# Ordering of the four beta-row reductions on the Vector engine in the weight-folding stage, and their place in the Vector instruction stream

A Trainium2 kernel in raw Bass, reviewed for correctness before it was run.

## The reference

~~~python
import numpy as np
import jax
import jax.numpy as jnp
def _softmax(x, axis=-1):
    return jax.nn.softmax(x, axis=axis)
def _gelu(x):
    return jax.nn.gelu(x, approximate=True)
def _silu(x):
    return jax.nn.silu(x)
def _sigmoid(x):
    return jax.nn.sigmoid(x)
def _layernorm(x, axis=-1, eps=1e-05):
    m = jnp.mean(x, axis=axis, keepdims=True)
    v = jnp.var(x, axis=axis, keepdims=True)
    return (x - m) / jnp.sqrt(v + eps)
def _scatter_add(tgt, idx, src, axis=0):
    return tgt.at[idx].add(src)
def _segment_sum(src, seg, n):
    return jax.ops.segment_sum(src, seg, n)
kernel_name = 'mk_recurrent_d1_jaxref_r4_894da2'
def setup_inputs(seed: int=0):
    np.random.seed(seed)
    _w = jnp.asarray
    def _L0_attn_setup():
        import jax, jax.numpy as jnp
        import numpy as np
        HIDDEN = 512
        KEY = 512
        EPS = 1e-05
        key = jax.random.key(seed)
        k1, k2, k3 = jax.random.split(key, 3)
        B, S = (4, 512)
        x = jax.random.normal(k1, (B, S, HIDDEN), dtype=jnp.float32)
        bq = 1.0 / np.sqrt(HIDDEN)
        qkv = jax.random.uniform(k2, (HIDDEN, KEY * 3), minval=-bq, maxval=bq, dtype=jnp.float32)
        bo = 1.0 / np.sqrt(KEY)
        o_proj = jax.random.uniform(k3, (KEY, HIDDEN), minval=-bo, maxval=bo, dtype=jnp.float32)
        gamma = jnp.ones((HIDDEN,), dtype=jnp.float32)
        beta = jnp.zeros((HIDDEN,), dtype=jnp.float32)
        return {'x': x, 'qkv': qkv, 'o_proj': o_proj, 'gamma': gamma, 'beta': beta}
    _L0_attn_in = _L0_attn_setup()
    def _L0_ffn_setup():
        import jax, jax.numpy as jnp
        import numpy as np
        from jax import lax
        E = 8
        K = 2
        D = 512
        H = 352
        NS = 2
        B, T = (2, 512)
        EPS = 1e-20
        HS = H * NS
        def _silu(v):
            return v * jax.nn.sigmoid(v)
        key = jax.random.key(seed)
        ks = jax.random.split(key, 8)
        s = 0.02
        return {'x': jax.random.normal(ks[0], (B, T, D), jnp.float32), 'router_w': jax.random.normal(ks[1], (E, D), jnp.float32) * 0.006, 'wg': jax.random.normal(ks[2], (E, D, H), jnp.float32) * s, 'wu': jax.random.normal(ks[3], (E, D, H), jnp.float32) * s, 'wd': jax.random.normal(ks[4], (E, H, D), jnp.float32) * s, 'sg': jax.random.normal(ks[5], (D, HS), jnp.float32) * s, 'su': jax.random.normal(ks[6], (D, HS), jnp.float32) * s, 'sd': jax.random.normal(ks[7], (HS, D), jnp.float32) * s}
    _L0_ffn_in = _L0_ffn_setup()
    _d = {'L0_attn_x': _L0_attn_in['x'], 'L0_attn_qkv': _L0_attn_in['qkv'], 'L0_attn_o_proj': _L0_attn_in['o_proj'], 'L0_attn_gamma': _L0_attn_in['gamma'], 'L0_attn_beta': _L0_attn_in['beta'], 'L0_ffn_router_w': _L0_ffn_in['router_w'], 'L0_ffn_wg': _L0_ffn_in['wg'], 'L0_ffn_wu': _L0_ffn_in['wu'], 'L0_ffn_wd': _L0_ffn_in['wd'], 'L0_ffn_sg': _L0_ffn_in['sg'], 'L0_ffn_su': _L0_ffn_in['su'], 'L0_ffn_sd': _L0_ffn_in['sd']}
    _x0 = _d['L0_attn_x']
    _d['L0_attn_x'] = jax.random.normal(jax.random.fold_in(jax.random.key(seed), 1), (4, 1024, 512), dtype=_x0.dtype)
    del _x0
    return _d
def reference(L0_attn_x, L0_attn_qkv, L0_attn_o_proj, L0_attn_gamma, L0_attn_beta, L0_ffn_router_w, L0_ffn_wg, L0_ffn_wu, L0_ffn_wd, L0_ffn_sg, L0_ffn_su, L0_ffn_sd):
    def _L0_attn_ref(x, qkv, o_proj, gamma, beta):
        import jax, jax.numpy as jnp
        import numpy as np
        HIDDEN = 512
        KEY = 512
        EPS = 1e-05
        residual = x
        mu = jnp.mean(x, axis=-1, keepdims=True)
        var = jnp.mean((x - mu) ** 2, axis=-1, keepdims=True)
        x_norm = (x - mu) / jnp.sqrt(var + EPS) * gamma + beta
        q = x_norm @ qkv[:, :KEY]
        k = x_norm @ qkv[:, KEY:2 * KEY]
        v = x_norm @ qkv[:, 2 * KEY:]
        scale = 1.0 / jnp.sqrt(jnp.float32(KEY))
        scores = jnp.einsum('bsk,btk->bst', q, k) * scale
        S_len = x.shape[1]
        causal = jnp.tril(jnp.ones((S_len, S_len), dtype=bool))
        scores = jnp.where(causal[None], scores, -jnp.inf)
        attn = jax.nn.softmax(scores, axis=-1)
        out = attn @ v
        out = out @ o_proj
        return out + residual
    def _L0_ffn_ref(x, router_w, wg, wu, wd, sg, su, sd):
        import jax, jax.numpy as jnp
        import numpy as np
        from jax import lax
        E = 8
        K = 2
        D = 512
        H = 352
        NS = 2
        B, T = (2, 512)
        EPS = 1e-20
        HS = H * NS
        def _silu(v):
            return v * jax.nn.sigmoid(v)
        b, t, d = x.shape
        xf = x.reshape(b * t, d)
        n = xf.shape[0]
        gates = jax.nn.softmax(xf @ router_w.T, axis=-1)
        topv, topi = lax.top_k(gates, K)
        masked = jnp.zeros_like(gates).at[jnp.arange(n)[:, None], topi].set(topv)
        masked = masked / (masked.sum(axis=-1, keepdims=True) + EPS)
        def step(acc, p):
            wg_e, wu_e, wd_e, g_e = p
            y = _silu(xf @ wg_e) * (xf @ wu_e) @ wd_e
            return (acc + y * g_e[:, None], None)
        routed, _ = lax.scan(step, jnp.zeros_like(xf), (wg, wu, wd, masked.T))
        shared = _silu(xf @ sg) * (xf @ su) @ sd
        return (routed + shared).reshape(b, t, d)
    x = L0_attn_x
    xn = _layernorm(x, axis=-1)
    s = _L0_attn_ref(xn, L0_attn_qkv, L0_attn_o_proj, L0_attn_gamma, L0_attn_beta)
    g = _silu(_L0_ffn_ref(xn, L0_ffn_router_w, L0_ffn_wg, L0_ffn_wu, L0_ffn_wd, L0_ffn_sg, L0_ffn_su, L0_ffn_sd))
    x = x + s * g
    return x
_drawn_inputs = setup_inputs
def setup_inputs(seed=0):
    import zlib
    import numpy as np
    out = dict(_drawn_inputs(seed))
    spreads = {'L0_attn_gamma': (1.0, 0.6), 'L0_attn_beta': (0.0, 0.8)}
    factors = {'L0_attn_qkv': 8.0,
     'L0_attn_o_proj': 8.0,
     'L0_ffn_router_w': 4.543,
     'L0_ffn_wg': 3.986,
     'L0_ffn_wu': 3.902,
     'L0_ffn_wd': 3.905}
    for name, (base, spread) in spreads.items():
        noise = np.random.default_rng([zlib.crc32(name.encode()), seed]).standard_normal(out[name].shape)
        drawn = base * np.exp(spread * noise) if base else spread * noise
        out[name] = jnp.asarray(drawn.astype(out[name].dtype))
    for name, factor in factors.items():
        out[name] = (out[name] * factor).astype(out[name].dtype)
    return out
~~~

## The kernel before

This version failed with a data race:

~~~text
RaceCondition: Single-core race (core 0)
WRITE(arena) without proper synchronization with prior op WRITE(arena) which is DVE instruction #20, but this WRITE is only synchronized with DVE instructions through #18.
Prior Instruction I-6993 : DVE TENSOR_TENSOR_REDUCE wait:S[o_beta_loaded]>=32 out=[dt.float32@arena_set+32516:[[52056, 128], [1, 512]], dt.float32@arena_set+33036:[[52056, 128], [1, 1]]] in=[dt.float32@pair0_set:[[1024, 128], [1, 512]], dt.float32@arena_set+32004:[[52056, 128], [1, 512]], 0, 16] isa_opcode=174 verify=True op_name=TENSOR_TENSOR_REDUCE rd1_en=True subdim=0 shape=CustomDveShape.TTSS imm2=0.0 row=1 perf_max=0 stateful=False 
Current Instruction I-6995 : DVE TENSOR_TENSOR_REDUCE wait:S[o_beta_loaded]>=32 out=[dt.float32@arena_set+32516:[[52056, 128], [1, 512]], dt.float32@arena_set+33037:[[52056, 128], [1, 1]]] in=[dt.float32@pair0_set+512:[[1024, 128], [1, 512]], dt.float32@arena_set+32004:[[52056, 128], [1, 512]], 0, 16] isa_opcode=174 verify=True op_name=TENSOR_TENSOR_REDUCE rd1_en=True subdim=0 shape=CustomDveShape.TTSS imm2=0.0 row=1 perf_max=0 stateful=False 
~~~

Parts that the change does not touch are left out, as marked.

~~~python
from contextlib import ExitStack
import concourse.bass as bass
from concourse import mybir
F32, F16 = mybir.dt.float32, mybir.dt.float16
I32, U32 = mybir.dt.int32, mybir.dt.uint32
ALU = mybir.AluOpType
ACT = mybir.ActivationFunctionType
AX = mybir.AxisListType.X
P = 128
S_XN = 64.0
S_W = 256.0
S_H = 16.0
S_QKVO = 64.0
S_FOLD = 16.0
S_Q = 4.0
LN_P = 6.931471805599453
EPS_LN = 1e-5
EPS_GATE = 1e-20
def mixture_attention_kernel(nc, x, qkv, o_proj, gamma, beta, router_w, wg, wu, wd, sg, su, sd, out):
    B, S, D = x.shape
    E, _, H = wg.shape
    N = B * S
    KC = D // P
    NT = N // P
    HC = -(-H // P)
    HP = HC * P
    HR = H - (HC - 1) * P
    NS = sg.shape[1] // H
    SLOT_TILES = 2 * NT + E - 1
    X_FLAT = x.rearrange("b s d -> (b s) d")
    OUT_FLAT = out.rearrange("b s d -> (b s) d")
    ROW = 2 * D + 16
    xn_rows = nc.dram_tensor("xn_rows", [N, ROW], F16, kind="Internal").ap()
    bias_row = nc.dram_tensor("bias_row", [D], F32, kind="Internal").ap()
    shared_rows = nc.dram_tensor("shared_rows", [N, D], F32, kind="Internal").ap()
    slot_rows = nc.dram_tensor("slot_rows", [SLOT_TILES * P, D], F32, kind="Internal").ap()
    folded = nc.dram_tensor("folded", [P, 2 * KC * 2 * D], F16, kind="Internal").ap()
    with ExitStack() as ctx:
        def sb(name, shape, dt):
            return ctx.enter_context(nc.sbuf_tensor(name, shape, dt))
        def sem(name):
            return ctx.enter_context(nc.semaphore(name))
# ... lines 43 to 50 left out
        wide = [ctx.enter_context(nc.psum_tensor(f"pair{i}", [P, 1024], F32)) for i in range(2)]
        banks = [wide[i // 2][:, (i % 2) * 512:(i % 2 + 1) * 512] for i in range(4)]
        banks += [ctx.enter_context(nc.psum_tensor(f"bank{i}", [P, 512], F32)) for i in range(4, 8)]
# ... lines 54 to 124 left out
        UNIT_SCALE = 1.0 / (S_XN * S_W)
        H_SCALE = S_H / (S_XN * S_W)
        Y_SCALE = 1.0 / (S_H * S_W)
        Q_SCALE = S_Q / (S_FOLD * S_XN)
        def router_part(part):
            return shared_in[:, 0, :, part, H:H + E]
        DEFERRED = (5, 9, 13, 17, 21, 25)
        USUAL = [n for n in range(NT) if n not in DEFERRED]
        LATE = len(USUAL)
# ... lines 134 to 168 left out
        IN_SPLITS = 2 * NS
# ... lines 170 to 178 left out
        NORM_CONSTS = 9
# ... lines 180 to 183 left out
        def stats(dve, t):
# ... lines 185 to 192 left out
            nc.vector.tensor_copy(mean[:, t:t + 1], mean_var[:, u, 0:1]).then_inc(stats_step, 1)
        def normalise(dve, t):
            u = t % 2
            v, s = nc.vector, root_seed[:, u, :]
# ... lines 197 to 231 left out
        PARTS = ((0, 0), (0, 1), (1, 0))
        def fold_programs():
# ... lines 234 to 259 left out
            S_AB = 16.0
# ... lines 261 to 273 left out
            small_step = sem("fold_small_step")
            ab_done = sem("ab_done")
            uw_done = sem("uw_done")
            bias_made = sem("bias_made")
# ... lines 278 to 296 left out
                if kind == "split_v":
                    return w_qkv[:, n, 2 * D:3 * D]
                if kind == "split_o":
                    return w_o[:, n, :]
                return banks[bank_of[on_pe.index(groups[g])]][:, :]
            def sync(sp):
                q_rows = qkv.rearrange("(c p) n -> p c n", p=P)
                for n in range(KC):
                    cols = slice(n * P, (n + 1) * P)
                    sp.dma_start(w_qkv[:, :, cols], q_rows[:, :, cols]).then_inc(q_loaded[n], 16)
                for i in range(2):
                    cols = slice(D + i * D // 2, D + (i + 1) * D // 2)
                    sp.dma_start(w_qkv[:, :, cols], q_rows[:, :, cols]).then_inc(k_loaded[i], 16)
                sp.dma_start(xb[0], X_FLAT[0:P, :]).then_inc(x_loaded[0], 16)
                for i in range(2):
                    rows = slice(i * KC // 2, (i + 1) * KC // 2)
                    sp.dma_start(w_qkv[:, rows, 2 * D:3 * D], q_rows[:, rows, 2 * D:3 * D]).then_inc(v_loaded[i], 16)
                sp.dma_start(beta_rows, beta.partition_broadcast(P)).then_inc(rest_loaded, 16)
                sp.dma_start(w_o, o_proj.rearrange("(c p) n -> p c n", p=P)).then_inc(rest_loaded, 16)
                sp.dma_start(xb[1], X_FLAT[P:2 * P, :]).then_inc(x_loaded[1], 16)
                def load_in(n):
                    b, m = n // 2, n % 2
                    raw, w = ((raw_gate, sg), (raw_up, su))[m]
                    sp.dma_start(raw[:, :, b * H:(b + 1) * H],
                                 w.rearrange("(c p) n -> p c n", p=P)[:, :, b * H:(b + 1) * H]
                                 ).then_inc(shared_in_loaded[n], 16)
                load_in(0)
                for k in range(KC):
                    sp.wait_ge(lo_done, made("split_v", 2, k))
                    sp.dma_start_transpose(v_turned[:, :, :, k * P:(k + 1) * P].rearrange("p s c t -> p (s c) t"),
                                           v_split[:, k].rearrange("p s n -> p (s n)")).then_inc(v_moved[k // 2], 16)
                for n in range(1, 2 * NS):
                    load_in(n)
                for b in range(NS):
                    rows, whole = sd[b * H:(b + 1) * H, :], (HC - 1) * P
                    sp.dma_start(raw_down[:, b, 0:HC - 1, :], rows[0:whole, :].rearrange("(c p) n -> p c n", p=P)
                                 ).then_inc(shared_down_loaded[b], 16)
                    sp.dma_start(raw_down[0:HR, b, HC - 1, :], rows[whole:H, :]).then_inc(shared_down_loaded[b], 16)
                for t in range(2):
                    turn_x16(sp, t)
                for t in range(2):
                    store_x16(sp, t)
            def sync_stores(sp):
                for m in range(2):
                    sp.wait_ge(lo_done, made("product", m, KC - 1))
                    sp.dma_start(folded[:, m * KC * 2 * D:(m + 1) * KC * 2 * D],
                                 fold[:, m].rearrange("p c s d -> p (c s d)")).then_inc(fold_stored, 16)
                sp.wait_ge(bias_made, 2)
                sp.dma_start(bias_row.rearrange("(c p) -> p c", p=P), bias_v[:, :],
                             allow_slow_non_contiguous=True).then_inc(bias_stored, 16)
            def gpsimd(pool):
                pool.memset(ident, 0.0).then_inc(zeroed, 1)
                pool.wait_ge(zeroed, 1)
                pool.affine_select(out=ident, in_=ident, compare_op=ALU.not_equal, fill=1.0, base=0,
                                   pattern=[[-1, P]], channel_multiplier=1).then_inc(ident_ready, 1)
                if HR < P:
                    pool.wait_ge(ident_ready, 1)
                    pool.memset(shared_down[HR:P, :, HC - 1], 0.0).then_inc(zeroed, 1)
                    pool.wait_ge(zeroed, 2)
                set_ = [0]
                for to, value in ((minus_half[:, :], -0.5),
                                  (var_slope[:, 0:1], 1.0), (var_slope[:, 1:2], (1.0 + EPS_LN) / (S_XN * S_XN)),
                                  (var_floor[:, 0:1], EPS_LN), (var_floor[:, 1:2], EPS_LN * EPS_LN / (S_XN * S_XN)),
                                  (unit_scales[:, 0:1], UNIT_SCALE * S_XN), (unit_scales[:, 1:2], H_SCALE * S_XN),
                                  (x16[0][:, 2 * D:ROW], 0.0), (x16[1][:, 2 * D:ROW], 0.0)):
                    pool.memset(to, value).then_inc(norm_consts, 1)
                    set_[0] += 1
                    pool.wait_ge(norm_consts, set_[0])
                assert set_[0] == NORM_CONSTS
                for t in range(2):
                    seed(pool, t, t)
                    x_low(pool, t)
            def tensor(pe):
                def turn(m, n):
                    pe.wait_ge(q_loaded[n] if m == 0 else k_loaded[n // 2], 16)
                    for k in range(KC):
                        last = pe.transpose(banks[m * KC + n][:, k * P:(k + 1) * P],
                                            w_qkv[:, k, m * D + n * P:m * D + (n + 1) * P], ident)
                    last.then_inc(group_done, 1)
                def turn_small():
                    pe.wait_ge(small_loaded, 48)
                    pe.wait_ge(lo_done, made("turn", 1, 1))
                    for c in range(KC):
                        pe.transpose(small[:, c * E:(c + 1) * E], rw[0:E, c * P:(c + 1) * P], ident[0:E, 0:E])
                    pe.transpose(small[:, KC * E:KC * E + 2 * KC], affine_rows[0:2 * KC, :],
                                 ident[0:2 * KC, 0:2 * KC]).then_inc(small_turned, 1)
                def product(m, n):
                    bank = banks[bank_of[on_pe.index(("product", m, n))]]
                    q = m * KC + n
                    if m == 1:
                        pe.wait_ge(v_moved[n // 2], 32)
                    if KC - 1 <= q < 2 * KC - 1:
                        pe.wait_ge(ab_done, q - KC + 2)
                    if q == 2 * KC - 1:
                        pe.wait_ge(lo_done, made("product", 0, 0))
                    for c in range(KC):
                        if n == 0:
                            pe.wait_ge(lo_done, made("turn", 1, c) if m == 0 else made("split_o", 0, c))
                        for i, (a, b) in enumerate(PARTS):
                            left, right = ((turned[:, 0, c, a], turned[:, 1, c, b]) if m == 0 else
                                           (v_turned[:, a, c], o_split[:, c, b]))
                            last = pe.matmul(bank[:, :], left[:, n * P:(n + 1) * P], right,
                                             start=(c == 0 and i == 0), stop=(c == KC - 1 and i == 2))
                    last.then_inc(group_done, 1)
                def beta_products():
                    pe.wait_ge(small_step, 3)
                    pe.wait_ge(lo_done, made("split_v", 2, KC - 1))
                    for n in range(KC):
                        at, cols = ab_at + 2 * n, slice(n * P, (n + 1) * P)
                        for k in range(KC):
                            pe.matmul(small[:, at:at + 2], v_split[:, k, 0, cols], beta_hi[:, k, :],
                                      start=(k == 0), stop=False)
                            last = pe.matmul(small[:, at:at + 1], v_split[:, k, 1, cols], beta_hi[:, k, 0:1],
                                             start=False, stop=(k == KC - 1))
                    last.then_inc(ab_done, 1)
                def bias_folds():
                    pe.wait_ge(small_step, 7)
                    for side, weights in enumerate((turned[:, 1], o_split)):
                        for n in range(KC):
                            at = uw_at + (side * KC + n) * 2
                            cols = slice(n * P, (n + 1) * P)
                            for c in range(KC):
                                pe.matmul(small[:, at:at + 2], weights[:, c, 0, cols], ab_hi[:, side, c, :],
                                          start=(c == 0), stop=False)
                                last = pe.matmul(small[:, at:at + 1], weights[:, c, 1, cols], ab_hi[:, side, c, 0:1],
                                                 start=False, stop=(c == KC - 1))
                    last.then_inc(uw_done, 1)
                pe.wait_ge(ident_ready, 1)
                for m in range(2):
                    for n in range(KC):
                        turn(m, n)
                for n in range(KC):
                    product(0, n)
                    if n == 0:
                        turn_small()
                for n in range(KC):
                    if n == KC - 1:
                        bias_folds()
                    product(1, n)
                    if n == 0:
                        beta_products()
            def banks_free(pe, b):
                pe.wait_ge(lo_done, made("product", 1, 0) if b == 0 else made("product", 1, 2))
            def scalar(act):
                act.dma_start(rw[0:E, :], router_w).then_inc(small_loaded, 16)
                act.dma_start(affine_rows[0:KC, :], gamma.rearrange("(c p) -> c p", p=P)).then_inc(small_loaded, 16)
                act.dma_start(affine_rows[KC:2 * KC, :], beta.rearrange("(c p) -> c p", p=P)).then_inc(small_loaded, 16)
                def high(kind, m, n):
                    g = groups.index((kind, m, n))
                    if kind == "split_v":
                        act.wait_ge(v_loaded[n // 2], 16)
                    elif kind == "split_o":
                        act.wait_ge(rest_loaded, 32)
                    else:
                        act.wait_ge(group_done, on_pe.index(groups[g]) + 1)
                    to, scale = group_target(g)
                    if (kind, m, n) == ("product", 0, 0):
                        act.wait_ge(affine_kept, 4)
                    nc.scalar.activation(to[:, 0, :], group_source(g), ACT.Copy, scale=scale).then_inc(hi_done, 1)
                def keep_small():
                    act.wait_ge(small_turned, 1)
                    nc.scalar.activation(router_part(0), rw_in, ACT.Copy, scale=S_W).then_inc(affine_kept, 1)
                    nc.scalar.activation(affine[:, :, :], affine_in, ACT.Copy).then_inc(affine_kept, 1)
                    nc.scalar.activation(gamma_fold, affine_in[:, 0, :], ACT.Copy, scale=S_FOLD / (S_QKVO * S_QKVO)
                                         ).then_inc(affine_kept, 1)
                    nc.scalar.activation(gamma_q[:, :], affine_in[:, 0, :], ACT.Copy, scale=Q_SCALE
                                         ).then_inc(affine_kept, 1)
                for m in range(2):
                    for n in range(KC):
                        high("turn", m, n)
                for k in range(KC):
                    high("split_v", 2, k)
                keep_small()
                high("product", 0, 0)
                for k in range(KC):
                    high("split_o", 0, k)
                act.wait_ge(xn_ready, 1)
                keep_x_high(0)
                for n in range(1, KC):
                    high("product", 0, n)
                high("product", 1, 0)
                split_hi(act, 0)
                split_hi(act, 1)
                act.wait_ge(xn_ready, 2)
                keep_x_high(1)
                high("product", 1, 1)
                high("product", 1, 2)
                split_hi(act, 2)
                high("product", 1, 3)
                split_hi(act, 3)
            def vector(dve):
                v = nc.vector
                def low(kind, m, n):
                    g = groups.index((kind, m, n))
                    dve.wait_ge(hi_done, g + 1)
                    to, scale = group_target(g)
                    v.scalar_tensor_tensor(to[:, 1, :], group_source(g), scale, to[:, 0, :],
                                           ALU.mult, ALU.subtract).then_inc(lo_done, 1)
                def beta_row(n):
                    dve.wait_ge(rest_loaded, 32)
                    v.tensor_tensor_reduce(weighed, banks[n][:, :], beta_rows, S_AB, 0.0, ALU.mult, ALU.add,
                                           accum_out=ab[:, 0, n:n + 1]).then_inc(ab_done, 1)
                def split_small():
                    dve.wait_ge(affine_kept, 4)
                    v.scalar_tensor_tensor(router_part(1), rw_in, S_W, router_part(0), ALU.mult, ALU.subtract
                                           ).then_inc(small_step, 1)
                    v.tensor_scalar(beta_hi[:, :, 0], affine[:, 1, :], S_AB, None, ALU.mult).then_inc(small_step, 1)
                    dve.wait_ge(small_step, 2)
                    v.scalar_tensor_tensor(beta_hi[:, :, 1], affine[:, 1, :], S_AB, beta_hi[:, :, 0],
                                           ALU.mult, ALU.subtract).then_inc(small_step, 1)
                def split_ab():
                    dve.wait_ge(ab_done, KC + 1)
                    v.tensor_reduce(ab_sum, ab_in, AX, ALU.add).then_inc(small_step, 1)
                    dve.wait_ge(small_step, 4)
                    v.tensor_scalar(ab[:, 1, :], ab_sum, 1.0 / S_QKVO, None, ALU.mult).then_inc(small_step, 1)
                    dve.wait_ge(small_step, 5)
                    v.tensor_copy(ab_hi[:, :, :, 0], ab).then_inc(small_step, 1)
                    dve.wait_ge(small_step, 6)
                    v.tensor_tensor(ab_hi[:, :, :, 1], ab, ab_hi[:, :, :, 0], ALU.subtract).then_inc(small_step, 1)
                def keep_bias():
                    dve.wait_ge(uw_done, 1)
                    v.tensor_reduce(uw.rearrange("p a c -> p (a c)"),
                                    small[:, uw_at:uw_at + 4 * KC].rearrange("p (n s) -> p n s", s=2),
                                    AX, ALU.add).then_inc(small_step, 1)
                    dve.wait_ge(small_step, 8)
                    v.scalar_tensor_tensor(bias_q[:, :], uw[:, 0, :], S_Q / (S_AB * S_QKVO),
                                           affine[:, 0, :], ALU.mult, ALU.mult).then_inc(bias_made, 1)
                    v.tensor_scalar(bias_v[:, :], uw[:, 1, :], S_Q / (S_AB * S_QKVO), None, ALU.mult
                                    ).then_inc(bias_made, 1)
                for m in range(2):
                    for n in range(KC):
                        low("turn", m, n)
                stats(dve, 0)
                for k in range(KC):
                    low("split_v", 2, k)
                split_small()
                beta_row(0)
                beta_row(1)
                normalise(dve, 0)
                low("product", 0, 0)
                for k in range(KC):
                    low("split_o", 0, k)
                beta_row(2)
                low("product", 0, 1)
                beta_row(3)
                low("product", 0, 2)
                stats(dve, 1)
                low("product", 0, 3)
                low("product", 1, 0)
                split_ab()
                split_lo(dve, 0)
                normalise(dve, 1)
                split_lo(dve, 1)
                low("product", 1, 1)
                low("product", 1, 2)
                split_lo(dve, 2)
                low("product", 1, 3)
                split_lo(dve, 3)
                keep_bias()
            return sync, sync_stores, gpsimd, tensor, banks_free, scalar, vector
        def gate_up(pe, xt, weights, g_bank, u_bank, g_width=H, u_at=H):
            for c in range(KC):
                for i, (a, b) in enumerate(PARTS):
                    for bank, col, width in ((g_bank, 0, g_width), (u_bank, u_at, H)):
                        last = pe.matmul(bank[:, 0:width], xt[:, a, c, :], weights(c, b, col, width),
                                         start=(c == 0 and i == 0), stop=(c == KC - 1 and i == 2))
            return last
        def down(pe, ht, weights, bank, start, stop):
            for c in range(HC):
                for i, (a, b) in enumerate(PARTS):
                    last = pe.matmul(bank[:, :], ht[:, a, c, :], weights(c, b),
                                     start=(start and c == 0 and i == 0), stop=(stop and c == HC - 1 and i == 2))
            return last
        def chunked(bank, chunks):
            return bank[:, 0:chunks * P].rearrange("p (c t) -> p c t", c=chunks)
        gate_tables = []
        exp_done = sem("exp_done")
        gate_step = sem("gate_step")
        gates_made = sem("gates_made")
        shared_stored = sem("shared_rows_stored")
        HALF = 512
        TH, NH = HALF // P, S // HALF
        QT = S // P
        early_at = xb_at + D * 4 + 64
        x2t_first, end4 = carve_ring(early_at, NH, [2, KC, HALF], F16)
        attn_fold, end4 = carve(end4, [2, KC, 2, D], F16)
        bias_rows, end4 = carve(end4, [D], F32)
        x2t_second, at4 = carve_ring(0, NH, [2, KC, HALF], F16)
        x2t = [x2t_first, x2t_second]
        fold_loaded = sem("fold_loaded")
        bias_loaded = sem("bias_loaded")
        slot_rows_stored = [sem("slot_y_stored0"), sem("slot_y_stored1")]
        x2_turned = [sem("x2_turned0"), sem("x2_turned1")]
        def turn_x2(sp, t):
            b, h, j = t // QT, t % QT // TH, t % TH
            sp.dma_start_transpose(x2t[b % 2][h][:, :, :, j * P:(j + 1) * P].rearrange("p s c t -> p (s c) t"),
                                   xn_rows[t * P:(t + 1) * P, 0:2 * D]).then_inc(x2_turned[t % 2], 16)
        gate_steps = [0]
        def gate_link(dve, ins):
            gate_steps[0] += 1
            ins.then_inc(gate_step, 1)
            dve.wait_ge(gate_step, gate_steps[0])
        def make_gates(dve):
            v = nc.vector
            rest, g1, g2, e2, z = gate_tables
            dve.wait_ge(exp_done, 2)
            gate_link(dve, v.tensor_reduce(z, rest, AX, ALU.add))
            gate_link(dve, v.reciprocal(g1, z))
            gate_link(dve, v.tensor_tensor(g2, g1, e2, ALU.mult))
            gate_link(dve, v.scalar_tensor_tensor(z, g1, EPS_GATE, g2, ALU.add, ALU.add))
            gate_link(dve, v.reciprocal(z, z))
            gate_link(dve, v.tensor_tensor(gate[:, 0, :], g1, z, ALU.mult))
            gate_link(dve, v.tensor_tensor(gate[:, 1, :], g2, z, ALU.mult))
            gate_link(dve, v.tensor_scalar(rstd[:, :], kept[:, :, 0], S_Q, None, ALU.mult))
            v.scalar_tensor_tensor(shift[:, :], mean[:, :], -1.0, rstd[:, :], ALU.mult, ALU.mult).then_inc(gates_made, 1)
        def expert_stages(fold):
            fold_sync, fold_stores, fold_gpsimd, fold_tensor, fold_banks_free, fold_scalar, fold_vector = fold
            assert NT == KC * E and KC == 4 and HC == 3 and NS == 2
            g_banks, u_banks = (banks[0], banks[2]), (banks[1], banks[3])
            y_bank, logit_bank = (banks[4], banks[6]), (banks[5], banks[7])
            rank_bank, count_bank, token_bank = banks[5], banks[7], banks[5]
            late_logits_done = sem("late_logits_done")
            late_logits_kept = sem("late_logits_kept")
            logits_kept = sem("logits_kept")
            late_turned = [sem("late_turned0"), sem("late_turned1")]
            gu_done = sem("gu_done")
            silu_done = sem("silu_done")
            h_ready = sem("h_ready")
            h_hi = sem("h_hi")
            h_lo = sem("h_lo")
            h_turned = [sem("h_turned0"), sem("h_turned1")]
            y_done = sem("y_done")
            y_ready = sem("y_ready")
            y_stored = shared_stored
            pads = sem("stage1_pads")
            down_padded = sem("down_padded")
            in_loaded = [sem("in_loaded0"), sem("in_loaded1")]
            in_hi = sem("in_hi")
            in_lo = sem("in_lo")
            down_loaded = sem("down_loaded")
            down_hi = sem("down_hi")
            down_lo = sem("down_lo")
            def routed_in(s):
                return range(USUAL[s] + 1, USUAL[s + 1] + 1) if s + 1 < LATE else ()
            def normal_in(s):
                return routed_in(s + 1)
            def rows_used(n):
                return 2 * USUAL.index(n) + 2
            SPLIT_STEPS = LATE - 2
            assert SPLIT_STEPS >= E * HC
            FULL = [s for s in range(SPLIT_STEPS) if len(normal_in(s)) < 2]
            def in_chunks(s):
                if s not in FULL:
                    return ()
                i, n = FULL.index(s), len(FULL)
                return range(i * E * KC // n, (i + 1) * E * KC // n)
            def down_chunks(s):
                return (s,) if s < E * HC else ()
            def down_rows(r):
                return P if r < HC - 1 else HR
            def w_in_part(i, part):
                return w_in[:, i // KC, i % KC, part, :]
            def w_down_part(i, part):
                return w_down[0:down_rows(i % HC), i // HC, i % HC, part, :]
            W = SLOT_TILES
            RING = 3
            PARTS_HOT = 4
            TG = NT // PARTS_HOT
            def tables_at(at, end, *kinds):
                made = []
                for shape, dt in kinds:
                    v, at = carve(at, shape, dt)
                    made.append(v)
                assert at <= end
                return made, at
            xb_size, in_size = D * 4, 2 * H * 4
            by_token, per_tile = ([NT, E], F32), ([NT], F32)
            (rest, cand, pick0, pick1), _ = tables_at(spare_at, spare_end, *[by_token] * 4)
            (tile_counts, running), _ = tables_at(xb_at, xb_at + xb_size, ([E, NT], F32), ([E, NT], F32))
            (both16, place, top0, top1, first_of, e2, z, g1, g2), _ = tables_at(
                in_stage_at, in_stage_at + in_size, ([NT, E], F16), by_token, *[per_tile] * 7)
            (slot_f, slot_hi, slot_lo, slot_hi_i, slot_lo_i, tiles_f, tiles_cum, base_slot, tiles_i, hot_tile2
             ), _ = tables_at(in_stage_at + in_size, in_stage_at + 2 * in_size, *[([2, NT], F32)] * 3,
                              *[([2, NT], I32)] * 2, *[([E], F32)] * 3, ([E], I32), ([TG, W], F16))
            (hot_tile0, hot_tile1), _ = tables_at(spare_at + NT * E * 4, spare_end, *[([TG, W], F16)] * 2)
            (segment, before, ones16), _ = tables_at(xb_at + xb_size, xb_at + 2 * xb_size, ([E, NT], F32), ([P], F16), ([P], F16))
            (column_e, expert_f), _ = tables_at(xb_at, xb_at + xb_size, ([W, E], F16), ([W], F32))
            hot_tile = (hot_tile0, hot_tile1, hot_tile2)
            hot_lane = [tables_at(at, at + xb_size, ([TG, P], F16))[0][0]
                        for at in (xb_at + xb_size, routed_end, routed_end + xb_size)]
            pick, top = (pick0, pick1), (top0, top1)
            gate_tables.extend((rest, g1, g2, e2, z))
            consts = sem("routing_consts")
            ones_set = sem("ones_set")
            step = sem("routing_step")
            exp_asked = sem("exp_asked")
            hot_used = sem("hot_used")
            picks_ready = sem("picks_ready")
            ranks_done = sem("ranks_done")
            lane_ready = sem("hot_lane_ready")
            hot_ready = sem("hot_tile_ready")
            experts_named = sem("experts_named")
            tokens_named = sem("tokens_named")
            CONSTS = 8
            steps = [0]
            def link(dve, ins):
                steps[0] += 1
                ins.then_inc(step, 1)
                dve.wait_ge(step, steps[0])
            def over_experts(v):
                return v.unsqueeze(2).to_broadcast([P, v.shape[1], E])
            def pick_best(dve, c):
                v = nc.vector
                if c == 0:
                    dve.wait_ge(gu_done, rows_used(NT - 3))
                    dve.wait_ge(consts, CONSTS)
                    dve.wait_ge(logits_kept, LATE)
                    dve.wait_ge(late_logits_kept, len(DEFERRED))
                src = logits[:, :, :] if c == 0 else rest
                link(dve, v.tensor_reduce(top[c], src, AX, ALU.max))
                link(dve, v.tensor_tensor(cand, src, over_experts(top[c]), ALU.is_equal))
                link(dve, v.tensor_tensor(cand, cand, rev[:].unsqueeze(1).to_broadcast([P, NT, E]), ALU.mult))
                link(dve, v.tensor_reduce(first_of, cand, AX, ALU.max))
                link(dve, v.tensor_tensor(pick[c], cand, over_experts(first_of), ALU.is_equal))
                if c == 0:
                    link(dve, v.scalar_tensor_tensor(rest.rearrange("p t e -> p (t e)"),
                                                pick[0].rearrange("p t e -> p (t e)"), -3e38,
                                                logits[:, :, :].rearrange("p t e -> p (t e)"),
                                                ALU.mult, ALU.add))
                else:
                    v.tensor_tensor(both16, pick[0], pick[1], ALU.add).then_inc(picks_ready, 1)
            def ask_exp():
                v = nc.vector
                v.tensor_tensor(rest, logits[:, :, :], over_experts(top[0]), ALU.subtract).then_inc(exp_asked, 1)
                v.tensor_tensor(g2, top[1], top[0], ALU.subtract).then_inc(exp_asked, 1)
            def count_slots(dve):
                v = nc.vector
                dve.wait_ge(x16_lo, NT)
                dve.wait_ge(ranks_done, 1)
# ... lines 736 to 789 left out
            ROUTING = LATE - 2
# ... lines 791 to 821 left out
            T = SLOT_TILES
# ... lines 823 to 850 left out
            with nc.Block() as block:
# ... lines 852 to 1233 left out
                def _(dve):
# ... lines 1235 to 1262 left out
                    for s in range(NT):
# ... lines 1264 to 1280 left out
                        for t in normal_in(s):
                            normalise(dve, t)
                        for i in down_chunks(s):
                            down_low(i)
# ... lines 1285 to 1306 left out
        def stage4():
            ORDER = list(range(1, QT, 2)) + list(range(QT - 2, -1, -2))
            QG = NH * KC
            PG = QG + QT
            BEGIN_GROUP, END_GROUP = {3: 0, 6: 1, 9: 2, 11: 3, 13: 4}, {5: 0, 8: 1, 11: 2, 13: 3}
            BEGIN_STEP, END_STEP = {1: 5, 3: 6, 5: 7}, {0: 4, 3: 5, 5: 6, 7: 7}
# ... lines 1313 to 1316 left out
            X_AHEAD = 4
# ... lines 1318 to 1332 left out
            SOFT = 1.0 / (S_Q * S_XN * float(D) ** 0.5)
# ... lines 1334 to 1687 left out
_INS = ['L0_attn_x', 'L0_attn_qkv', 'L0_attn_o_proj', 'L0_attn_gamma', 'L0_attn_beta', 'L0_ffn_router_w',
        'L0_ffn_wg', 'L0_ffn_wu', 'L0_ffn_wd', 'L0_ffn_sg', 'L0_ffn_su', 'L0_ffn_sd']
_OUTS = [((4, 1024, 512), 'float32')]
def kernel(**inputs):
# ... lines 1692 to 1697 left out
    for name in _INS:
        a = _np.ascontiguousarray(inputs[name])
        arrays[f"in_{name}_dram"] = a
        args.append(nc.dram_tensor(f"in_{name}_dram", a.shape, _mybir.dt.from_np(a.dtype), kind="ExternalInput").ap())
    for i, (shape, dtype) in enumerate(_OUTS):
        dt = _mybir.dt.from_np(_np.dtype(dtype))
        args.append(nc.dram_tensor(f"out_{i}_dram", shape, dt, kind="ExternalOutput").ap())
# ... lines 1705 to 1709 left out
~~~

## The change

The four `beta_row` reductions share one scratch tile, `weighed`, and the previous version let the first two write it with nothing between them. Each `beta_row(n)` now waits until `ab_done` has counted the `n` reductions before it. `normalise(dve, 0)` moves between the first two reductions, so that useful work covers the time until the first one completes.

~~~diff
--- before.py
+++ after.py
@@ -493,8 +493,9 @@
                     v.scalar_tensor_tensor(to[:, 1, :], group_source(g), scale, to[:, 0, :],
                                            ALU.mult, ALU.subtract).then_inc(lo_done, 1)
                 def beta_row(n):
                     dve.wait_ge(rest_loaded, 32)
+                    wait(dve, ab_done, n)
                     v.tensor_tensor_reduce(weighed, banks[n][:, :], beta_rows, S_AB, 0.0, ALU.mult, ALU.add,
                                            accum_out=ab[:, 0, n:n + 1]).then_inc(ab_done, 1)
                 def split_small():
                     dve.wait_ge(affine_kept, 4)
@@ -530,10 +531,10 @@
                 for k in range(KC):
                     low("split_v", 2, k)
                 split_small()
                 beta_row(0)
+                normalise(dve, 0)
                 beta_row(1)
-                normalise(dve, 0)
                 low("product", 0, 0)
                 for k in range(KC):
                     low("split_o", 0, k)
                 beta_row(2)
~~~

## The check

The check is the build for the chip, then a run in the instruction-level simulator with its race detector on. The run must end, and the outputs must be finite and agree with the reference within bounds. The ways it can end:

A. it passes
B. a data race: two accesses to the same memory (SBUF, PSUM or DRAM) that nothing orders, a PSUM bank conflict among them
C. a semaphore race: a wait that different increments can meet, or an increment or clear that is not ordered with a wait and can change what the wait sees
D. deadlock or hang: instructions wait on each other for ever, whether the build finds the cycle, the simulator stops, or the run times out
E. NaN or inf turns up in an output or on the way
F. wrong values: finite, but they differ from the reference by more than the check allows
G. a read of memory that was never written or still holds another tile's data, or an access out of bounds
H. the build refuses the kernel: no space, an operand or instruction that the hardware rules do not allow, or a check of the builder such as low-precision accumulation
I. the chip stops the program with an error

## The review, before the run

**`weighed`, write after write on DVE.** All four reductions write this scratch tile. The earlier report shows that program order on DVE does not count as synchronisation. The Vector engine page of the Trainium skill likewise says that the pipeline drain does not make a same-engine read-after-write safe. The new line `wait(dve, ab_done, n)` gives waits of 0, 1, 2 and 3. It is sound only if the first three increments of `ab_done` always come from rows 0, 1 and 2.

**Who increments `ab_done`.** Each `beta_row` adds one on DVE, which makes four. `beta_products` also ends with `last.then_inc(ab_done, 1)` on PE. The total is five, and `split_ab` waits for all of them with `dve.wait_ge(ab_done, KC + 1)`, which is safe. Every other wait is partial.

**When the PE increment can land.** PE runs `product(1, 0)` and then `beta_products()`.
- `product(1, 0)` has q = 4, so it waits for `ab_done >= 2`. The values 1 and 2 can therefore come only from rows 0 and 1, and the waits of rows 1 and 2 hold.
- `product(1, 0)` also waits for `made("split_o", 0, c)` up to c = 3. On DVE, `low("split_o", 0, 3)` comes just before `beta_row(2)`, so this does not imply that row 2 is done.
- `beta_products` waits for `small_step >= 3` and the last `split_v`. Both precede row 0.

The third increment can thus be row 2 on DVE or `beta_products` on PE, with nothing ordering them.

**Waits that this ambiguity reaches.**
- `beta_row(3)` waits for 3. Rows 0 and 1 plus `beta_products` satisfy it with row 2 still writing `weighed`. The `low("product", 0, 1)` between them waits on `hi_done`, which ACT raises without depending on row 2.
- `product(1, 1)` has q = 5 and waits for `ab_done >= 3`, after PE has issued its own increment. Rows 0 and 1 plus that increment are enough. The apparent purpose of the wait is to free bank 2, which `beta_row(2)` reads as `banks[n]`. The bank map itself is in a hidden part.
- `product(1, 2)` has q = 6 and waits for 4, which rows 0 to 2 plus PE can meet before row 3 has read bank 3.

The two PE waits are older than this change; the wait in row 3 is new. The earlier run stopped at row 1, so it says nothing about them. Likely timing helps: row 2 follows `split_o` at once, while PE still has matmuls and the 32 small products to do. Rows 2 and 3 may therefore finish first, and the values would come out right. A detector that reasons about order should still object, either to the semaphore or to the access it fails to protect.

**Deadlock.** Row 0 has no wait on `ab_done`, and row n needs only earlier rows. PE's q = 3 and q = 4 need rows 0 and 1. Those rows depend on `rest_loaded` and on `affine_kept`, which follows `turn_small` after `product(0, 0)`. Moving `normalise(dve, 0)` ahead of row 1 delays q = 4, and no visible dependency of `normalise` runs through q = 4. No cycle found.

**The move and memory overlap.** Rows 2 and 3 already ran after `normalise(dve, 0)` and used the same `weighed` and `beta_rows`. Moving row 1 behind it adds no new kind of overlap.

**`beta_rows` and `ab`.** `rest_loaded >= 32` is the full total of two DMAs. Each row writes its own column of `ab`, and `split_ab` waits for all five increments. Safe.

**The helper `wait`.** Its definition is not visible. The call with n = 0 suggests that it skips or trivially passes a zero wait. A missing name would stop the build, which is unlikely.

**Numerics, shapes and dtypes.** These are unchanged.

The least trusted place is `ab_done` at value 3, where PE and DVE both count on one semaphore: first `beta_row(3)`, then `product(1, 1)`.

Chances: A 20%, B 20%, C 53%, D 2%, E 1%, F 1%, G 1%, H 2%, I 0%.

Forecast: C.

## The result

The version failed with a semaphore race.

~~~text
SemaphoreRace: PE (I-2062) increments semaphore 159:ab_done from 4 to 5 and is not ordered after DVE (I-7024)'s wait for it >= 3, which can be met by DVE (I-13107) (incremented it to 3) and also by this update: on hardware the wait may pass after either.
~~~

## The repair

A later version passed the same check. Against the failing version:

~~~diff
--- before.py
+++ after.py
@@ -402,19 +402,19 @@
                     pe.wait_ge(small_step, 3)
                     pe.wait_ge(lo_done, made("split_v", 2, KC - 1))
                     for n in range(KC):
                         at, cols = ab_at + 2 * n, slice(n * P, (n + 1) * P)
                         for k in range(KC):
                             pe.matmul(small[:, at:at + 2], v_split[:, k, 0, cols], beta_hi[:, k, :],
                                       start=(k == 0), stop=False)
                             last = pe.matmul(small[:, at:at + 1], v_split[:, k, 1, cols], beta_hi[:, k, 0:1],
                                              start=False, stop=(k == KC - 1))
-                    last.then_inc(ab_done, 1)
+                    last.then_inc(uw_done, 1)
                 def bias_folds():
                     pe.wait_ge(small_step, 7)
                     for side, weights in enumerate((turned[:, 1], o_split)):
                         for n in range(KC):
                             at = uw_at + (side * KC + n) * 2
                             cols = slice(n * P, (n + 1) * P)
                             for c in range(KC):
                                 pe.matmul(small[:, at:at + 2], weights[:, c, 0, cols], ab_hi[:, side, c, :],
                                           start=(c == 0), stop=False)
@@ -500,28 +500,29 @@
                 def split_small():
                     dve.wait_ge(affine_kept, 4)
                     v.scalar_tensor_tensor(router_part(1), rw_in, S_W, router_part(0), ALU.mult, ALU.subtract
                                            ).then_inc(small_step, 1)
                     v.tensor_scalar(beta_hi[:, :, 0], affine[:, 1, :], S_AB, None, ALU.mult).then_inc(small_step, 1)
                     dve.wait_ge(small_step, 2)
                     v.scalar_tensor_tensor(beta_hi[:, :, 1], affine[:, 1, :], S_AB, beta_hi[:, :, 0],
                                            ALU.mult, ALU.subtract).then_inc(small_step, 1)
                 def split_ab():
-                    dve.wait_ge(ab_done, KC + 1)
+                    dve.wait_ge(ab_done, KC)
+                    dve.wait_ge(uw_done, 1)
                     v.tensor_reduce(ab_sum, ab_in, AX, ALU.add).then_inc(small_step, 1)
                     dve.wait_ge(small_step, 4)
                     v.tensor_scalar(ab[:, 1, :], ab_sum, 1.0 / S_QKVO, None, ALU.mult).then_inc(small_step, 1)
                     dve.wait_ge(small_step, 5)
                     v.tensor_copy(ab_hi[:, :, :, 0], ab).then_inc(small_step, 1)
                     dve.wait_ge(small_step, 6)
                     v.tensor_tensor(ab_hi[:, :, :, 1], ab, ab_hi[:, :, :, 0], ALU.subtract).then_inc(small_step, 1)
                 def keep_bias():
-                    dve.wait_ge(uw_done, 1)
+                    dve.wait_ge(uw_done, 2)
                     v.tensor_reduce(uw.rearrange("p a c -> p (a c)"),
                                     small[:, uw_at:uw_at + 4 * KC].rearrange("p (n s) -> p n s", s=2),
                                     AX, ALU.add).then_inc(small_step, 1)
                     dve.wait_ge(small_step, 8)
                     v.scalar_tensor_tensor(bias_q[:, :], uw[:, 0, :], S_Q / (S_AB * S_QKVO),
                                            affine[:, 0, :], ALU.mult, ALU.mult).then_inc(bias_made, 1)
                     v.tensor_scalar(bias_v[:, :], uw[:, 1, :], S_Q / (S_AB * S_QKVO), None, ALU.mult
                                     ).then_inc(bias_made, 1)
                 for m in range(2):
~~~

## Which parts matter

Each of these was run through the same check:

- only the part of the repair at lines 411 to 411 (from `last.then_inc(ab_done, 1)`) of the failing version: deadlocked ("DeadlockException: Deadlock detected! / simulate(): machine quiescent with 67 timeline(s) still parked — deadlock: /   core 0 I-13101: parked on DeviceAcquire { device: Engine { engine: Activation, component: WAIT_STAGE }, role: OTHER, parts: DeviceParts { mask: 65535, mode: 0 } }")
- only the part of the repair at lines 509 to 509 (from `dve.wait_ge(ab_done, KC + 1)`) of the failing version: failed with a semaphore race, as before
- only the part of the repair at lines 518 to 518 (from `dve.wait_ge(uw_done, 1)`) of the failing version: failed with a semaphore race, as before
- the repair without its part at lines 411 to 411 (from `last.then_inc(ab_done, 1)`) of the failing version: failed with a semaphore race, as before
- the repair without its part at lines 509 to 509 (from `dve.wait_ge(ab_done, KC + 1)`) of the failing version: deadlocked ("DeadlockException: Deadlock detected! / simulate(): machine quiescent with 67 timeline(s) still parked — deadlock: /   core 0 I-13101: parked on DeviceAcquire { device: Engine { engine: Activation, component: WAIT_STAGE }, role: OTHER, parts: DeviceParts { mask: 65535, mode: 0 } }")
- the repair without its part at lines 518 to 518 (from `dve.wait_ge(uw_done, 1)`) of the failing version: passed the check

## Why

**The fault.** `ab_done` is raised from two engines. On DVE each `beta_row(n)` adds one, four in all. On PE, `beta_products` ends with `last.then_inc(ab_done, 1)`, a fifth. The changed version adds `wait(dve, ab_done, n)`, which reads a value n as "rows 0 to n-1 are done". That reading fails where the PE increment can be one of the n.

**Which wait is named.** The DVE waits on `ab_done` ask for 0, 1, 2 and 3 in the rows and for `KC + 1` in `split_ab`. The only one for 3 is in `beta_row(3)`, so I-7024 belongs to that row. Only rows raise `ab_done` on DVE, and they run in order, so the increment to 3 is row 2's.

**Why PE is not ordered after it.** PE runs `product(1, 0)` before `beta_products()`. With q = 4, `pe.wait_ge(ab_done, q - KC + 2)` asks for 2, which guarantees rows 0 and 1 only. The `split_o` waits lead to DVE work before `beta_row(2)`. The waits inside `beta_products` lead to DVE work before row 0. Nothing makes PE's increment follow row 3's wait, so rows 0 and 1 plus PE can also make 3.

In the simulated run PE came last, "from 4 to 5". The report therefore concerns an order that was possible, not one that occurred.

The earlier increments are safe: PE cannot increment until 2 has been reached, so the waits for 1 and 2 can be met by rows alone.

**The repair.** Its first part moves the PE increment to `uw_done`. `ab_done` then has a single producer engine, and each value names a definite set of rows. This removes the ambiguity rather than hiding it. By the code, it also corrects the waits for 3 and 4 in `product(1, 1)` and `product(1, 2)`, which the PE increment could help to meet.

The other two parts carry the new counts through.
- `split_ab` now waits for `KC` on `ab_done` and for 1 on `uw_done`. That 1 can only be `beta_products`: `bias_folds` follows it on PE and first waits for `small_step >= 7`, which `split_ab` produces.
- `keep_bias` now waits for 2 on `uw_done`, since the first increment no longer means that `bias_folds` is done.

**What the runs decide.** No part suffices alone. The first part alone deadlocks, and so does the repair without the `split_ab` part. All four `ab_done` increments stand before `split_ab` on DVE, and `split_ab` asks for a fifth that no instruction gives. The repair without its first part races as before. So do the `split_ab` part alone and the `keep_bias` part alone, because PE still increments `ab_done`.

The repair without the `keep_bias` part passed the check, so the first two parts together were enough for it. The code offers a likely reason: `low("product", 1, 3)` stands before `keep_bias` on DVE, and `product(1, 3)` follows `bias_folds` on PE, so the waits on `group_done` and `hi_done` already put `keep_bias` after `bias_folds`. The wait for 2 states that order directly.

Moving `normalise(dve, 0)` between rows 0 and 1 is not involved; the repair leaves it in place.

**Not settled.** The deadlock text names only an Activation instruction, so the runs do not show which line it is. Whether the older PE waits would have been reported by themselves is not shown either: the first version stopped earlier, at rows 0 and 1.

## On a chip

The tool states that on hardware the wait may pass after either increment, and the code supports that. `beta_row(3)` could then start to write the scratch `weighed` with no wait having confirmed that row 2 is done, though `low("product", 0, 1)` stands between them on DVE and no run shows the writes overlapping. By the same arithmetic `product(1, 1)` could pass its wait for 3 before row 2 has read `banks[2]`, which could spoil values if that product reuses the bank, but the bank map is in a left-out part and no run shows wrong values.

## The review in hindsight

The forecast was right, and for the reason the tool gave. The deciding step was to list every producer of `ab_done` and find the earliest value at which PE's increment can land: `product(1, 0)` waits for 2, so "The third increment can thus be row 2 on DVE or `beta_products` on PE, with nothing ordering them." It then named `beta_row(3)` as the first wait affected, which is the wait for 3 in the report.

It also judged that likely timing would give the right count, and the simulated run agrees, since PE's increment was the last. It saw that `split_ab`, waiting for all five, was safe. No real flaw stands out; the 20% for a data race covered the unprotected access to `weighed` that the same ambiguity would allow.

## What to carry to other kernels

When a wait for a partial count is added to an existing semaphore, list every increment of that semaphore on every engine. For each wait value, work out whether another engine's increment could be among those that meet it; a wait for the full total can be safe where a partial one is not. When an increment moves to another semaphore, recount every wait on both: here a missed recount in `split_ab` gave a deadlock, while one in `keep_bias` passed the check, apparently because other waits already gave the order.
